# A change to a kernel

A Trainium2 kernel in raw Bass. Each change is traced through the code before it is run; then its result is given, and at the end why.

## The inputs

From the reference program:

~~~python
kernel_name = 'mk_cond_seq_d2_seqx_r4_29a394'
~~~

The reference program's inputs, by name, type and shape:

~~~text
x: float32 [16, 256, 256]
cond_2048: float32 [16, 512]
mask_BxSx1_fk1: float32 [16, 256, 1]
mask_BxS_ik0: int32 [16, 256]
L0_cond_ln_w: float32 [256]
L0_cond_ln_b: float32 [256]
L0_cond_Wq: float32 [256, 256]
L0_cond_bq: float32 [256]
L0_cond_Wk: float32 [256, 256]
L0_cond_bk: float32 [256]
L0_cond_Wv: float32 [256, 256]
L0_cond_bv: float32 [256]
L0_cond_W_emb: float32 [512, 512]
L0_cond_b_emb: float32 [512]
L0_cond_ln2_w: float32 [256]
L0_cond_ln2_b: float32 [256]
L0_cond_W_out: float32 [256, 256]
L0_cond_b_out: float32 [256]
L1_cond_norm_scale: float32 [256]
L1_cond_norm_bias: float32 [256]
L1_cond_Wq: float32 [256, 256]
L1_cond_bq: float32 [256]
L1_cond_Wk: float32 [256, 256]
L1_cond_bk: float32 [256]
L1_cond_Wv: float32 [256, 256]
L1_cond_bv: float32 [256]
L1_cond_film_emb_W: float32 [512, 512]
L1_cond_film_emb_b: float32 [512]
L1_cond_film_norm_scale: float32 [256]
L1_cond_film_norm_bias: float32 [256]
L1_cond_film_out_W: float32 [256, 256]
L1_cond_film_out_b: float32 [256]
~~~

## The kernel

This version passes the check below. Parts that the changes do not touch are left out, as marked.

~~~python
from contextlib import ExitStack
import concourse.bass as bass
from concourse import mybir
P = 128
ACT = mybir.ActivationFunctionType
ALU = mybir.AluOpType
F32 = mybir.dt.float32
F16 = mybir.dt.float16
I32 = mybir.dt.int32
AX_X = mybir.AxisListType.X
EPS = 1e-5
Z_SCALE = 256.0
W_SCALE = 64.0
G_SCALE = 64.0
QKV_SCALE = Z_SCALE * W_SCALE
G = 32
OUT_SCALE = G_SCALE * W_SCALE * 2.0
MASK0 = 1.0e6
MASK1 = 1.0e30
BIG = 3.0e38
COLUMNS = 14
class Item:
    def __init__(self, index, sequences, layers):
        self.index = index
        self.parity = index % 2
        self.exists = 0 <= index < sequences * layers
        self.layer = index // sequences
        self.sequence = index - self.layer * sequences
        self.first_two = index < 2
        self.starts_layer = index % sequences == 0
def two_layers(nc, x, cond_t, mask0_row, mask1_row, mask0_col, mask1_col, identity, indicators,
               columns, rows, w_in, w_emb, w_out, out):
    B, S, D = x.shape
    L = w_in.shape[0]
    TE = w_emb.shape[1]
    T, C, EC = S // P, D // P, TE // P
    DH = (32, 16)
    HEADS = [D // d for d in DH]
    HC = [P // d for d in DH]
    N = T * D
    W = 3 * D
    LAST = B * L
    SCALE_ON_DVE, SHIFT_ON_DVE = LAST - 2, LAST - 2
# ... lines 44 to 50 stand in the diff
    x_dram = x.rearrange("b (t p) f -> p b t f", p=P)
    out_dram = out.rearrange("b (t p) f -> p b t f", p=P)
    mask_dram = nc.dram_tensor("mask_rows", (L, B, S), F32, kind="Internal").ap()
    film_dram = nc.dram_tensor("film_rows", (L, 4 * B, P), F32, kind="Internal").ap()
    ctx = ExitStack()
    with ctx:
        def sb(name, shape, dt=F32):
            return ctx.enter_context(nc.sbuf_tensor(name, shape, dt))
        def pair(name, shape, dt=F32):
            return [sb(f"{name}{i}", shape, dt) for i in range(2)]
        def bank(name, banks=1):
            return ctx.enter_context(nc.psum_tensor(name, [P, banks * BANK], F32))
        def sem(name):
            return ctx.enter_context(nc.semaphore(name))
        x_all = sb("x_all", [P, B * N])
        ident = sb("ident", [P, P])
        head_ind = sb("head_ind", [P, sum(HC)])
        block_mask = [None, sb("block_mask1", [P, P])]
        col = sb("col", [P, L * COLUMNS])
        w_raw = [sb(f"w_raw{l}", [P, C * W]) for l in range(L)]
        wo_raw = [sb(f"wo_raw{l}", [P, C * D]) for l in range(L)]
        bo = 2 * D
        wemb = [sb(f"wemb{l}", [P, EC * 2 * D]) for l in range(L)]
        row_b = [sb(f"row_b{l}", [P, 3 * D]) for l in range(L)]
        w_hi = [sb(f"w_hi{l}", [P, C * W], F16) for l in range(L)]
        w_lo = [sb(f"w_lo{l}", [P, C * W], F16) for l in range(L)]
        lnw = [sb(f"lnw{l}", [P, C]) for l in range(L)]
        wo_hi = [sb(f"wo_hi{l}", [P, C * D], F16) for l in range(L)]
        wo_lo = [sb(f"wo_lo{l}", [P, C * D], F16) for l in range(L)]
        fold = [sb(f"fold{l}", [P, C * P]) for l in range(L)]
        kb = [sb(f"kb{l}", [P, C * P]) for l in range(L)]
        qv_row = sb("qv_row", [P, 2 * D])
        bias_row, bias_ones = sb("bias_row", [1, 2 * D]), sb("bias_ones", [1, P])
        cond = sb("cond", [P, EC * B])
        cond_s = sb("cond_s", [P, EC * G])
        film_parts, part_sum = sb("film_parts", [P, 2 * D]), sb("part_sum", [P, B])
        cond_tanh_half = sb("cond_tanh_half", [P, EC * B])
        film = [sb(f"film{l}", [P, 4 * B]) for l in range(L)]
        film_col = [sb(f"film_col{l}", [P, 4 * B]) for l in range(L)]
        film_row = [sb(f"film_row{l}", [4 * B, P]) for l in range(L)]
        v_mask = [sb(f"v_mask{l}", [P, B * T]) for l in range(L)]
        m0c = sb("m0c", [P, B * T])
        m1c = sb("m1c", [P, B * T], I32)
        m0r = sb("m0r", [B, S])
# ... lines 95 to 153 left out
        g_turned, gt_made = map(sem, ("g_turned", "gt_made"))
# ... lines 155 to 165 left out
        y_done, y_rsum_ready, y_n_ready, y_bn, y_stats_ready = map(
            sem, ("y_done", "y_rsum_ready", "y_n_ready", "y_bn", "y_stats_ready"))
        y_ve_ready, y_rstd_ready, y_z_ready, h_half_ready, h_half_late, h_late = map(
            sem, ("y_ve_ready", "y_rstd_ready", "y_z_ready", "h_half_ready", "h_half_late", "h_late"))
        h_ready, th_ready, g_ready, g_hi_ready, g_lo_ready = map(
            sem, ("h_ready", "th_ready", "g_ready", "g_hi_ready", "g_lo_ready"))
        x_plus_ready, o_done, x_new, out_out = map(sem, ("x_plus_ready", "o_done", "x_new", "out_out"))
        block = ctx.enter_context(nc.Block())
        def item(front, back):
            return Item(front - back, B, L)
        def at(j):
            return Item(j, B, L)
        def do(operation, a, *rest):
            if a.exists:
                operation(a, *rest)
# ... lines 181 to 206 left out
        def out_bank(a):
            late = (ps_eo[:, :], ps_k[:, :], ps_eq[:, :], ps_y[:, 0:BANK], ps_y[:, BANK:2 * BANK])
            return late[(a.index - LAST_OUTS) % len(late)] if a.index >= LAST_OUTS else ps_eo[:, :]
# ... lines 210 to 214 left out
        def _(sp):
# ... lines 216 to 271 left out
            def turn_g_high(a):
                j, p = a.index, a.parity
                sp.wait_ge(g_hi_ready, j + 1)
                if not a.first_two:
                    sp.wait_ge(o_done, j - 1)
                sp.dma_start_transpose(gt_hi[p][:, :].rearrange("p (m r) -> p m r", r=P), g_hi[p][:, :])\
                  .then_inc(gt_hi_in[p], 16)
            def turn_g_low(a):
                j, p = a.index, a.parity
                sp.wait_ge(g_lo_ready, j + 1)
                if not a.first_two:
                    sp.wait_ge(o_done, j - 1)
                sp.dma_start_transpose(gt_lo[p][:, :].rearrange("p (m r) -> p m r", r=P), g_lo[p][:, :])\
                  .then_inc(gt_lo_in[p], 16)
            def store(a):
                if a.layer == L - 1:
                    sp.wait_ge(x_new, a.index + 1)
                    sp.dma_start(out_dram[:, a.sequence:a.sequence + 1],
                                 sequence_of(a).rearrange("p (a t f) -> p a t f", a=1, t=T)).then_inc(out_out, 16)
            def first_steps():
                load_column_terms()
                load_k_weights()
                load_masks()
                load_qv_weights()
                store_mask_rows()
                load_bias_rows()
                mask_row(at(0))
                mask_row(at(1))
                mask_row(at(2))
                mask_row(at(3))
                store_film_rows(0)
                film_rows_of(at(0))
                turn_z_low(at(4))
                turn_z_high(at(4))
                mask_row(at(4))
                film_rows_of(at(1))
                turn_z_low(at(5))
                turn_z_high(at(5))
                mask_row(at(5))
                film_rows_of(at(2))
                mask_row(at(6))
                turn_z_low(at(6))
                turn_z_high(at(6))
                turn_g_high(at(0))
                turn_g_low(at(0))
                mask_row(at(7))
                film_rows_of(at(3))
                turn_g_high(at(1))
                turn_z_low(at(7))
                turn_z_high(at(7))
                turn_g_low(at(1))
                film_rows_of(at(4))
                turn_z_low(at(8))
                turn_z_high(at(8))
                mask_row(at(8))
                film_rows_of(at(5))
                turn_g_low(at(2))
                turn_g_high(at(2))
                turn_z_low(at(9))
                turn_z_high(at(9))
            def step(s):
                do(film_rows_of, item(s, 10))
                do(mask_row, item(s, 7))
# ... lines 335 to 342 stand in the diff
                store(at(25))
                store(at(26))
                store(at(27))
                store(at(28))
                store(at(29))
                store(at(30))
                store(at(31))
            first_steps()
            for s in range(16, 43):
                step(s)
            last_steps()
            sp.wait_ge(out_out, 16 * B)
        @block.scalar
        def _(act):
            def load(tile, source, sem):
                act.dma_start(tile, source).then_inc(sem, 16)
            def load_chunked(tile, source, chunks, sem):
                load(tile[:, :].rearrange("p (c n) -> p c n", c=chunks), source.rearrange("(c p) n -> p c n", p=P), sem)
            def load_sequences(first, n, sem):
                load(x_all[:, first * N:(first + n) * N].rearrange("p (a t f) -> p a t f", a=n, t=T),
                     x_dram[:, first:first + n], sem)
            def load_group(i):
                load_sequences(*X_GROUPS[i], x_in[i])
            def load_identity():
                load(ident[:, :], identity, ident_in)
            def load_indicators():
                load(head_ind[:, :], indicators, const_in)
            def exp_table():
                act.wait_ge(consts_made, 1)
                nc.scalar.activation(act_first[:, :], neg_half[:, :], ACT.Exp)
            def load_embedding(l, c):
                load(wemb[l][:, c * 2 * D:(c + 1) * 2 * D], w_emb[l, c * P:(c + 1) * P, :], wemb_in[l])
            def load_out_weights(l):
                load_chunked(wo_raw[l], w_out[l], C, wo_in[l])
            def load_in_weights(l):
                load_chunked(w_raw[l], w_in[l], C, wqv_in[l])
            def load_rows(l):
                load(row_b[l][:, :], rows[l].partition_broadcast(P), rows_in[l])
            def load_cond():
                load(cond[:, :], cond_t, cond_in)
                load(m0c[:, :], mask0_col, cond_in)
                load(m1c[:, :], mask1_col, cond_in)
            def cond_half_tanh():
                act.wait_ge(cond_in, 48)
                nc.scalar.activation(cond_tanh_half[:, :], cond[:, :], ACT.Tanh, scale=0.5).then_inc(cond_tanh, 1)
            def k_weights_high(l):
                for c in range(C):
                    act.wait_ge(wk_full, C * l + c + 1)
                    w = slice(c * W, c * W + D)
                    nc.scalar.activation(w_hi[l][:, w], w_raw[l][:, w], ACT.Copy).then_inc(wk_high, 1)
            def qv_weights_high(l):
                for c in range(C):
                    act.wait_ge(wqv_full, C * l + c + 1)
                    w = slice(c * W + D, (c + 1) * W)
                    nc.scalar.activation(w_hi[l][:, w], w_raw[l][:, w], ACT.Copy).then_inc(wqv_high, 1)
            def out_weights_high(l):
                act.wait_ge(wo_in[l], 16)
                nc.scalar.activation(wo_hi[l][:, :], wo_raw[l][:, :], ACT.Copy, scale=W_SCALE).then_inc(wo_hi_made, 1)
            def film_parts_copy(l):
                act.wait_ge(film_parts_done, l + 1)
                if l:
                    act.wait_ge(film_done, l)
                nc.scalar.activation(film_parts[:, :], film_part_rows, ACT.Copy).then_inc(film_parts_in, 1)
            def film_rows(l):
                act.wait_ge(film_turned_done, l + 1)
                nc.scalar.activation(film_row[l][:, :], film_turned, ACT.Copy).then_inc(film_row_ready, 1)
            def x_normalise(a):
                j, p = a.index, a.parity
                act.wait_ge(x_shift_ready, j + 1)
                if not a.first_two:
                    act.wait_ge(*z_read(j - 2))
                for t in range(T):
                    last = nc.scalar.activation(part(z[p], t), part(sequence_of(a), t), ACT.Identity,
                                                scale=x_rstd[p][:, t:t + 1], bias=x_shift[p][:, t:t + 1])
                last.then_inc(z_ready, 1)
            def z_high(a):
                j, p = a.index, a.parity
                act.wait_ge(z_ready, j + 1)
                if j - 2 >= EARLY:
                    act.wait_ge(zt_hi_in[p], z_landed(j - 2))
                    act.wait_ge(*z_read(j - 2))
                nc.scalar.activation(z_hi[p][:, :], z[p][:, :], ACT.Identity, bias=z_plus[:, 0:1]).then_inc(z_hi_ready, 1)
            def turned_z_high(a):
                j, p = a.index, a.parity
                act.wait_ge(z_turned, j + 1)
                if not a.first_two:
                    act.wait_ge(k_done, j - 1)
                    for t in range(T):
# ... lines 431 to 437 stand in the diff
                act.wait_ge(k_neg_ready, j + 1)
                if not a.first_two:
                    act.wait_ge(ekr_done, j - 1)
                    act.wait_ge(k_rsum_ready, j - 1)
                for c in range(C):
                    last = nc.scalar.activation(part(ek[p], c), part(k_neg[p], c), ACT.Exp, scale=-1.0,
                                                bias=k_neg_max[p][:, c:c + 1], accum_out=k_sum[p][:, c:c + 1])
                last.then_inc(ek_ready, 1)
            def scale_exp_k(a):
                if a.layer == 1:
                    j, p = a.index, a.parity
                    act.wait_ge(k_rsum_ready, j + 1)
                    for c in range(C):
                        last = nc.scalar.activation(part(ek[p], c), part(ek[p], c), ACT.Copy, scale=k_rsum[p][:, c:c + 1])
                    last.then_inc(ek_scaled, 1)
            def exp_k_turned(a):
                j, p = a.index, a.parity
                act.wait_ge(ekr_done, j + 1)
                if not a.first_two:
                    act.wait_ge(att_done, j - 1)
                nc.scalar.activation(ek_row[p][:, :], ps_eo[:, :], ACT.Copy).then_inc(ek_row_ready, 1)
            def v_masked(a, t):
                j, p = a.index, a.parity
                act.wait_ge(qv_done[t], j + 1)
                if a.index == 0:
                    act.wait_ge(vmask_made, 1)
                if not a.first_two:
                    act.wait_ge(att_done, j - 1)
                m = t * B + a.sequence
                nc.scalar.activation(part(v[p], t), ps_qv[:, t * BANK + D:(t + 1) * BANK], ACT.Copy,
                                     scale=v_mask[a.layer][:, m:m + 1]).then_inc(v_ready[t], 1)
            def exp_q(a):
                j, p = a.index, a.parity
                act.wait_ge(q_sub_ready, j + 1)
                if not a.first_two:
                    act.wait_ge(eqt_done, j - 1)
                nc.scalar.activation(eq[p][:, :], q_sub[p][:, :], ACT.Exp, scale=1.0 / QKV_SCALE).then_inc(eq_ready, 1)
            def exp_q_turned(a):
                j, p = a.index, a.parity
                act.wait_ge(eqt_done, j + 1)
                if not a.first_two:
                    act.wait_ge(y_done, j - 1)
                nc.scalar.activation(eq_t[p][:, :], ps_eq[:, :], ACT.Copy).then_inc(eq_t_ready, 1)
            def half_tanh(a):
# ... lines 482 to 485 left out
                elif j <= LATE:
# ... lines 487 to 490 left out
            def g_high(a):
                j, p = a.index, a.parity
                act.wait_ge(g_ready, j + 1)
                if not a.first_two:
                    act.wait_ge(gt_hi_in[p], 8 * (j - p))
                    act.wait_ge(g_lo_ready, j - 1)
                nc.scalar.activation(g_hi[p][:, :], ps_g[:, :], ACT.Copy, scale=G_SCALE).then_inc(g_hi_ready, 1)
            def first_steps():
# ... lines 499 to 568 left out
                g_high(at(0))
# ... lines 570 to 578 left out
                g_high(at(1))
# ... lines 580 to 591 left out
                g_high(at(2))
# ... lines 593 to 598 left out
            def step(s):
                do(exp_q, item(s, 6))
                if s == 17:
                    qv_weights_high(1)
                do(half_tanh, item(s, 9))
                do(v_masked, item(s, 5), 1)
                do(scale_exp_k, item(s, 5))
                if s == 15:
                    film_parts_copy(1)
                do(exp_q_turned, item(s, 6))
                if s == 19:
                    film_rows(1)
                do(g_high, item(s, 9))
                do(x_normalise, item(s, 2))
                do(z_high, item(s, 2))
                do(exp_k_turned, item(s, 5))
                do(exp_k, item(s, 4))
                do(v_masked, item(s, 4), 0)
                if s == 16:
                    k_weights_high(1)
                if s == 12:
                    out_weights_high(1)
            def last_steps():
                exp_q(at(28))
                half_tanh(at(25))
                v_masked(at(29), 1)
                g_high(at(25))
                exp_q_turned(at(28))
                scale_exp_k(at(29))
                exp_k_turned(at(29))
                exp_k(at(30))
                half_tanh(at(26))
                v_masked(at(30), 0)
                exp_q(at(29))
                v_masked(at(30), 1)
                scale_exp_k(at(30))
                g_high(at(26))
                exp_q_turned(at(29))
                exp_q(at(30))
                half_tanh(at(27))
                exp_k(at(31))
                exp_q_turned(at(30))
                exp_k_turned(at(30))
                scale_exp_k(at(31))
                v_masked(at(31), 1)
                v_masked(at(31), 0)
                exp_k_turned(at(31))
# ... lines 646 to 657 stand in the diff
            for s in range(12, 34):
                step(s)
            last_steps()
        @block.gpsimd
        def _(pool):
            pool.wait_ge(consts_made, 1)
            def indicators_in_place():
                pool.wait_ge(const_in, 16)
                first = 0
                for l in range(L):
                    for p in range(2):
                        sums = att_e[l][p][:, :].rearrange("p (c h e) -> p c h e", c=C, e=DH[l] + 1)[:, :, :, DH[l]]
                        for c in range(C):
                            last = pool.tensor_copy(sums[:, c, :], head_ind[:, first:first + HC[l]])
                    first += HC[l]
                last.then_inc(ind_made, 1)
            def k_weights_low(l):
                for c in range(C):
                    pool.wait_ge(wk_high, C * l + c + 1)
                    w = slice(c * W, c * W + D)
                    last = pool.tensor_tensor(w_lo[l][:, w], w_raw[l][:, w], w_hi[l][:, w], ALU.subtract)
                last.then_inc(wk_ready[l], 1)
            def qv_weights_low(l):
                for c in range(C):
                    pool.wait_ge(wqv_high, C * l + c + 1)
                    w = slice(c * W + D, (c + 1) * W)
                    last = pool.tensor_tensor(w_lo[l][:, w], w_raw[l][:, w], w_hi[l][:, w], ALU.subtract)
                last.then_inc(wqv_ready[l], 1)
            def x_variance(a):
                if a.index >= X_VAR_ON_DVE:
                    j = a.index
                    pool.wait_ge(x_stats_ready, j + 1)
                    pool.wait_ge(x_rstd_ready, j - 1)
                    x_variance_of(a, pool).then_inc(x_ve_ready, 1)
            def x_power(a):
                j, p = a.index, a.parity
                pool.wait_ge(*varied(j))
                if not a.first_two:
                    pool.wait_ge(z_ready, j - 1)
                pool.tensor_tensor(x_rstd[p][:, :], x_ve[p][:, :], neg_half[:, :], ALU.pow).then_inc(x_rstd_ready, 1)
            def y_power(a):
                j, p = a.index, a.parity
                pool.wait_ge(y_ve_ready, j + 1)
                if not a.first_two:
# ... lines 702 to 834 left out
        def _(dve):
# ... lines 836 to 929 left out
            def x_statistics(a):
# ... lines 931 to 933 left out
                if a.layer == 1:
                    dve.wait_ge(x_new, j - B + 1)
# ... lines 936 to 1042 left out
            def y_sums(a):
                _, sums, r = y_views(a)
                if not a.first_two:
                    dve.wait_ge(y_n_ready, a.index - 1)
                dve.wait_ge(y_done, a.index + 1)
                vec.reciprocal(r, sums).then_inc(y_rsum_ready, 1)
            def y_divide(a):
# ... lines 1050 to 1055 left out
                vec.tensor_tensor(y_n[p][:, :].rearrange("p (t h d) -> p t h d", t=T, d=DH[l]), y,
                                  r.unsqueeze(3).to_broadcast([P, T, HEADS[l], DH[l]]), ALU.mult).then_inc(y_n_ready, 1)
            def y_statistics(a):
                j, p = a.index, a.parity
                dve.wait_ge(y_n_ready, j + 1)
# ... lines 1061 to 1100 left out
            def gate(a):
                j, p = a.index, a.parity
                dve.wait_ge(th_ready, j + 1)
                g = z[p][:, :] if j >= LATE else ps_g[:, :]
                if j - 2 >= LATE:
                    dve.wait_ge(g_turned, j - LATE - 1)
                vec.scalar_tensor_tensor(g, ps_g[:, :], 1.0, h[p][:, :], ALU.add, ALU.mult).then_inc(g_ready, 1)
            def g_low(a):
                j, p = a.index, a.parity
                dve.wait_ge(g_hi_ready, j + 1)
                if not a.first_two:
                    dve.wait_ge(gt_lo_in[p], 8 * (j - p))
                vec.scalar_tensor_tensor(g_lo[p][:, :], ps_g[:, :], G_SCALE, g_hi[p][:, :], ALU.mult, ALU.subtract)\
                   .then_inc(g_lo_ready, 1)
            def residual(a):
                j, p = a.index, a.parity
                dve.wait_ge(o_done, j + 1)
                dve.wait_ge(x_plus_ready, j + 1)
                vec.scalar_tensor_tensor(sequence_of(a), out_bank(a), 1.0 / OUT_SCALE, sequence_of(a),
                                         ALU.mult, ALU.add).then_inc(x_new, 1)
            constants()
            def first_steps():
# ... lines 1123 to 1214 left out
                g_low(at(0))
# ... lines 1216 to 1224 left out
                g_low(at(1))
# ... lines 1226 to 1236 left out
                z_low(at(8))
                k_sums(at(6))
                y_aggregate(at(4))
            def step(s):
                do(att_scale, item(s, 5))
                do(y_variance, item(s, 6))
                if s > B + 4:
                    do(x_offset, item(s, 1))
                if s == 8:
                    k_weights(1)
                if s == 22:
                    out_weights_low(1)
                if s == 16:
                    film_columns(1)
                do(gate, item(s, 8))
                do(q_maximum, item(s, 4))
                if s <= B + 4:
                    do(x_offset, item(s, 1))
                if s == 8:
                    qv_bias_row(1)
                do(residual, item(s, 10))
                do(q_shift, item(s, 4))
                do(g_low, item(s, 8))
                do(k_shift, item(s, 3))
                do(y_sums, item(s, 5))
                do(x_statistics, item(s, 0))
                do(y_divide, item(s, 5))
                do(x_aggregate, item(s, 0))
                do(y_statistics, item(s, 5))
                if s == 9:
                    qv_weights(1)
                do(k_sums, item(s, 3))
                do(y_aggregate, item(s, 5))
                do(z_low, item(s, 1))
            def last_steps():
                y_variance(at(29))
                gate(at(27))
                q_maximum(at(31))
                att_scale(at(30))
                q_shift(at(31))
                g_low(at(27))
                residual(at(25))
                att_scale(at(31))
# ... lines 1280 to 1286 stand in the diff
                y_aggregate(at(30))
                y_divide(at(31))
                y_variance(at(30))
                film_scale(at(30))
                y_statistics(at(31))
                gate(at(29))
                y_aggregate(at(31))
# ... lines 1294 to 1300 stand in the diff
                residual(at(28))
                gate(at(31))
                residual(at(29))
                residual(at(30))
                residual(at(31))
            first_steps()
            for s in range(10, 35):
                step(s)
            last_steps()
        @block.tensor
        def _(pe):
            mm, turn = nc.tensor.matmul, nc.tensor.transpose
            PARTS_BEFORE_QV_ROWS = (0, 1)
            Y_BEFORE_PARTS = (0, 9)
            FILMS_BEFORE_K_ROWS = (0, 1)
            TURNS_BEFORE_K_ROWS = (0, 1)
            K_ROWS_BEFORE_FILM = (1, 2)
            TURNS_BEFORE_FILM = (0, 1)
            FILMS_BEFORE_TURN = (1, 2)
            K_ROWS_BEFORE_TURN = (1, 2)
            Y_BEFORE_K_ROWS = (0, 3)
            Y_BEFORE_QV_ROWS = (0, 3)
            Y_BEFORE_FILM = (0, 11)
            Y_BEFORE_TURN = (0, 13)
            def k_weight_rows(l):
                pe.wait_ge(wk_in[0] if l == 0 else wqv_in[l], 16)
                pe.wait_ge(fold_ready, l + 1)
                if l == 0:
                    pe.wait_ge(ident_in, 16)
                else:
                    pe.wait_ge(wk_full, C * l)
                if FILMS_BEFORE_K_ROWS[l]:
                    pe.wait_ge(film_made, FILMS_BEFORE_K_ROWS[l])
                if TURNS_BEFORE_K_ROWS[l]:
                    pe.wait_ge(film_row_ready, TURNS_BEFORE_K_ROWS[l])
                if Y_BEFORE_K_ROWS[l]:
                    pe.wait_ge(y_n_ready, Y_BEFORE_K_ROWS[l])
                for c in range(C):
                    mm(k_weight_row, part(fold[l], c, P), w_raw[l][:, c * W:c * W + D], start=(c == 0), stop=False)
                for d in range(C):
                    last = mm(part(k_weight_row, d, P), part(kb[l], d, P), ident[:, :], start=False, stop=(d == C - 1))
                last.then_inc(k_rows_done, 1)
            def qv_weight_rows(l):
                pe.wait_ge(wqv_in[l], 16)
# ... lines 1345 to 1349 left out
                if Y_BEFORE_QV_ROWS[l]:
                    pe.wait_ge(y_n_ready, Y_BEFORE_QV_ROWS[l])
# ... lines 1352 to 1359 left out
            def film_products(l):
# ... lines 1361 to 1368 left out
                if Y_BEFORE_PARTS[l]:
                    pe.wait_ge(y_n_ready, Y_BEFORE_PARTS[l])
                for c in range(EC):
                    last = mm(film_part_rows[c * G:(c + 1) * G], cond_s[:, c * G:(c + 1) * G],
                              wemb[l][:, c * 2 * D:(c + 1) * 2 * D], start=True, stop=True, tile_position=(0, c * G))
                last.then_inc(film_parts_done, 1)
            def film_part_sums(l):
                pe.wait_ge(film_parts_in, l + 1)
                pe.wait_ge(part_sum_made, 1)
                if K_ROWS_BEFORE_FILM[l]:
                    pe.wait_ge(wk_full, C * K_ROWS_BEFORE_FILM[l])
                if TURNS_BEFORE_FILM[l]:
                    pe.wait_ge(film_row_ready, TURNS_BEFORE_FILM[l])
                elif l:
                    pe.wait_ge(film_made, l)
                if Y_BEFORE_FILM[l]:
                    pe.wait_ge(y_n_ready, Y_BEFORE_FILM[l])
                for e in range(2 * C):
                    last = mm(film_sums[:, e * B:(e + 1) * B], film_parts[:, e * P:(e + 1) * P], part_sum[:, :],
                              start=True, stop=True)
                last.then_inc(film_done, 1)
            def turn_film(l):
                pe.wait_ge(film_col_ready, l + 1)
                if l == 0:
                    pe.wait_ge(ident_in, 16)
                if FILMS_BEFORE_TURN[l]:
                    pe.wait_ge(film_made, FILMS_BEFORE_TURN[l])
                if K_ROWS_BEFORE_TURN[l]:
                    pe.wait_ge(wk_full, C * K_ROWS_BEFORE_TURN[l])
                if Y_BEFORE_TURN[l]:
                    pe.wait_ge(y_n_ready, Y_BEFORE_TURN[l])
                turn(film_turned, film_col[l][:, :], ident[:, :]).then_inc(film_turned_done, 1)
            def turn_z(a):
                j, p = a.index, a.parity
                pe.wait_ge(z_ready, j + 1)
                if j == 0:
                    pe.wait_ge(ident_in, 16)
                else:
                    pe.wait_ge(zt_lo_made, j)
                for t in range(T):
                    for c in range(C):
                        n = t * D + c * P
                        last = turn(ps_g[:, n:n + P], z[p][:, n:n + P], ident[:, :])
                last.then_inc(z_turned, 1)
            def turn_g(a):
                j, p = a.index, a.parity
                pe.wait_ge(g_ready, j + 1)
                if j - 2 < LATE:
# ... lines 1417 to 1422 stand in the diff
                        last = turn(turned_g_bank(a)[:, n:n + P], z[p][:, n:n + P], ident[:, :])
                last.then_inc(g_turned, 1)
            def wait_for_turned_z(a):
                j, p = a.index, a.parity
                if j < EARLY:
                    pe.wait_ge(zt_hi_made, j + 1)
                    pe.wait_ge(zt_lo_made, j + 1)
                else:
                    pe.wait_ge(zt_hi_in[p], z_landed(j))
                    pe.wait_ge(zt_lo_in[p], z_landed(j))
            def project_k(a):
                j, p, l = a.index, a.parity, a.layer
                wait_for_turned_z(a)
                if a.starts_layer:
                    pe.wait_ge(wk_ready[l], 1)
                if j > 0:
                    pe.wait_ge(k_neg_ready, j)
                for d in range(C):
                    n = 0
                    for c in range(C):
                        for w, zz in ((w_hi, zt_hi), (w_hi, zt_lo), (w_lo, zt_hi)):
                            last = mm(part(ps_k, d).rearrange("p (t s) -> p t s", t=T),
                                      w[l][:, c * W + d * P:c * W + (d + 1) * P],
                                      zz[p][:, :].rearrange("p (t c s) -> p t c s", t=T, c=C)[:, :, c, :],
                                      start=(n == 0), stop=(n == 3 * C - 1))
                            n += 1
                last.then_inc(k_done, 1)
            def project_qv(a, t):
                j, p, l = a.index, a.parity, a.layer
                wait_for_turned_z(a)
                if a.starts_layer:
                    pe.wait_ge(wqv_ready[l], 1)
                if j > 0:
                    pe.wait_ge(q_sub_ready, j)
                n = 0
                for c in range(C):
                    for zz, w in ((zt_hi, w_hi), (zt_hi, w_lo), (zt_lo, w_hi)):
                        last = mm(part(ps_qv, t, BANK), zz[p][:, (t * C + c) * P:(t * C + c + 1) * P],
                                  w[l][:, c * W + D:(c + 1) * W], start=(n == 0), stop=(n == 3 * C - 1))
                        n += 1
                last.then_inc(qv_done[t], 1)
            def turn_exp_k(a, bank_before):
                j, p = a.index, a.parity
                if a.layer == 0:
                    pe.wait_ge(ek_ready, j + 1)
                else:
                    pe.wait_ge(ek_scaled, j - B + 1)
                if bank_before.exists:
                    pe.wait_ge(x_new, bank_before.index + 1)
                elif j > 0:
                    pe.wait_ge(ek_row_ready, j)
                for t in range(T):
                    for c in range(C):
                        last = turn(ps_eo[:, t * D + c * P:t * D + (c + 1) * P],
                                    ek[p][:, c * S + t * P:c * S + (t + 1) * P], ident[:, :])
                last.then_inc(ekr_done, 1)
            def out_products(a):
                j, p, l = a.index, a.parity, a.layer
                pe.wait_ge(gt_hi_in[p], 8 * (j - p) + 16)
                pe.wait_ge(gt_lo_in[p], 8 * (j - p) + 16)
                for t in range(T):
                    n = 0
                    for c in range(C):
                        for gg, w in ((gt_hi, wo_hi), (gt_hi, wo_lo), (gt_lo, wo_hi)):
                            last = mm(part(out_bank(a), t), gg[p][:, (t * C + c) * P:(t * C + c + 1) * P], part(w[l], c),
                                      start=(n == 0), stop=(n == 3 * C - 1))
                            n += 1
                last.then_inc(o_done, 1)
            def project_out(a, bank_before):
                j, l = a.index, a.layer
                if a.starts_layer:
                    pe.wait_ge(wo_ready, l + 1)
                if bank_before.exists:
                    pe.wait_ge(ek_row_ready, bank_before.index + 1)
                else:
                    pe.wait_ge(x_new, j)
                out_products(a)
            def project_last_out(a):
                j, l = a.index, a.layer
                late = j - LAST_OUTS
                if late == 0:
# ... lines 1504 to 1519 stand in the diff
                                  start=(c == 0), stop=(c == C - 1))
                last.then_inc(o_done, 1)
            def turn_exp_q(a, bank_before):
                j, p = a.index, a.parity
                pe.wait_ge(eq_ready, j + 1)
                if bank_before.exists:
                    pe.wait_ge(att_e_ready, bank_before.index + 1)
                elif j > 0:
                    pe.wait_ge(eq_t_ready, j)
                for c in range(C):
                    for t in range(T):
                        last = turn(ps_eq[:, c * S + t * P:c * S + (t + 1) * P],
                                    eq[p][:, t * D + c * P:t * D + (c + 1) * P], ident[:, :])
                last.then_inc(eqt_done, 1)
            def attend(a, bank_before):
                j, p, l = a.index, a.parity, a.layer
                pe.wait_ge(ek_row_ready, j + 1)
                for t in range(T):
                    pe.wait_ge(v_ready[t], j + 1)
                if bank_before.exists:
                    pe.wait_ge(eq_t_ready, bank_before.index + 1)
                elif j > 0:
                    pe.wait_ge(att_e_ready, j)
                left, right = (ek_row, v) if l == 0 else (v, ek_row)
                for c in range(C):
                    for t in range(T):
                        for u in range(P // G):
                            tile = slice(t * D + c * P + u * G, t * D + c * P + (u + 1) * G)
                            last = mm(ps_eq[u * G:(u + 1) * G, c * G:(c + 1) * G], left[p][:, tile], right[p][:, tile],
                                      start=(t == 0), stop=(t == T - 1), tile_position=(0, u * G))
                last.then_inc(att_done, 1)
            def attention_out(a):
                j, p, l = a.index, a.parity, a.layer
                E = HC[l] * (DH[l] + 1)
                pe.wait_ge(eq_t_ready, j + 1)
                pe.wait_ge(att_e_ready, j + 1)
                if j == 0:
                    pe.wait_ge(ind_made, 1)
                else:
                    pe.wait_ge(y_n_ready, j)
                for n in range(L):
                    if j == Y_BEFORE_K_ROWS[n]:
                        pe.wait_ge(wk_full, C * (n + 1))
# ... lines 1563 to 1640 left out
                project_k(at(8))
                attention_out(at(6))
                turn_exp_k(at(7), at(1))
                project_qv(at(8), 0)
                project_qv(at(8), 1)
                attend(at(7), at(6))
                project_out(at(2), at(7))
                turn_exp_q(at(7), at(7))
                project_k(at(9))
                attention_out(at(7))
                turn_exp_k(at(8), at(2))
                project_qv(at(9), 0)
                project_out(at(3), at(8))
                attend(at(8), at(7))
                project_qv(at(9), 1)
                turn_exp_q(at(8), at(8))
            def step(s):
                do(project_k, item(s, 3))
                do(attention_out, item(s, 5))
                do(turn_exp_k, item(s, 4), item(s, 10))
                do(project_qv, item(s, 3), 0)
                if s == 17:
                    turn_film(1)
                if s == 15:
                    film_part_sums(1)
                do(attend, item(s, 4), item(s, 5))
                do(project_qv, item(s, 3), 1)
                if s == 13:
                    film_products(1)
                do(project_out, item(s, 9), item(s, 4))
                do(turn_exp_q, item(s, 4), item(s, 4))
            def last_steps():
                project_k(at(31))
                attention_out(at(29))
                turn_exp_k(at(30), at(24))
                turn_exp_q(at(30), at(-1))
                project_qv(at(31), 1)
                project_qv(at(31), 0)
                turn_exp_k(at(31), at(-1))
                attend(at(30), at(30))
                project_last_out(at(25))
                attend(at(31), at(-1))
                attention_out(at(30))
                turn_exp_q(at(31), at(31))
# ... lines 1685 to 1693 stand in the diff
            first_steps()
            for s in range(13, 34):
                step(s)
            last_steps()
def kernel(**inputs):
    import numpy as np
    import concourse.bacc as bacc
    from concourse.bass_utils import run_bass_kernel_spmd as run
    f = {n: np.asarray(a) for n, a in inputs.items()}
    P, B, S = 128, f["x"].shape[0], f["x"].shape[1]
    names = [dict(lw="L0_cond_ln_w", lb="L0_cond_ln_b", q="L0_cond_Wq", bq="L0_cond_bq", k="L0_cond_Wk", bk="L0_cond_bk",
                  v="L0_cond_Wv", bv="L0_cond_bv", e="L0_cond_W_emb", be="L0_cond_b_emb", l2w="L0_cond_ln2_w",
                  l2b="L0_cond_ln2_b", o="L0_cond_W_out", bo="L0_cond_b_out"),
             dict(lw="L1_cond_norm_scale", lb="L1_cond_norm_bias", q="L1_cond_Wq", bq="L1_cond_bq", k="L1_cond_Wk",
                  bk="L1_cond_bk", v="L1_cond_Wv", bv="L1_cond_bv", e="L1_cond_film_emb_W", be="L1_cond_film_emb_b",
                  l2w="L1_cond_film_norm_scale", l2b="L1_cond_film_norm_bias", o="L1_cond_film_out_W",
                  bo="L1_cond_film_out_b")]
    def column(a):
        return a.reshape(-1, P).T
    def head_indicators():
        return np.concatenate([np.arange(P)[:, None] // d == np.arange(P // d)[None, :] for d in (32, 16)], 1)
    arrays = {
        "x": f["x"],
        "cond_t": f["cond_2048"].T.reshape(-1, P, B).transpose(1, 0, 2).reshape(P, -1),
        "mask0_row": f["mask_BxSx1_fk1"].reshape(B, S),
        "mask1_row": f["mask_BxS_ik0"],
        "mask0_col": f["mask_BxSx1_fk1"].reshape(B, S // P, P).transpose(2, 1, 0).reshape(P, -1),
        "mask1_col": f["mask_BxS_ik0"].reshape(B, S // P, P).transpose(2, 1, 0).reshape(P, -1),
        "identity": np.eye(P, dtype=np.float32),
        "indicators": head_indicators().astype(np.float32),
        "columns": np.concatenate([np.concatenate([column(f[n[i]]) for i in ("lw", "lb", "bk", "be", "l2w", "l2b")], 1)
                                   for n in names], 1),
        "rows": np.stack([np.concatenate([f[n[i]] for i in ("bq", "bv", "bo")]) for n in names]),
        "w_in": np.stack([np.concatenate([f[n[i]] for i in ("k", "q", "v")], 1) for n in names]),
        "w_emb": np.stack([f[n["e"]] for n in names]),
        "w_out": np.stack([f[n["o"]] for n in names]),
    }
    arrays = {n: np.ascontiguousarray(a) for n, a in arrays.items()}
    nc = bacc.Bacc("TRN2", target_bir_lowering=False, num_devices=1)
    aps = {n: nc.dram_tensor(f"in_{n}", a.shape, mybir.dt.from_np(a.dtype), kind="ExternalInput").ap()
           for n, a in arrays.items()}
    out = nc.dram_tensor("out_0", f["x"].shape, F32, kind="ExternalOutput").ap()
    two_layers(nc, out=out, **aps)
    r = run(nc, [{f"in_{n}": a for n, a in arrays.items()}], core_ids=[0])
    return r.results[0]["out_0"]
~~~

## The check

Each version is built for the chip and then run in the instruction-level simulator with its race detector on. The run must end, and the outputs must be finite and agree with the reference within bounds. A version can fail by a data race, a semaphore race, a deadlock, NaN or inf, wrong values, a read of memory that it has not written, or a refusal by the build. The simulator fills memory that was never written with NaN and refuses most reads of bytes that still belong to an earlier tile.

## Change 1, to the kernel above

~~~diff
--- before.py
+++ after.py
@@ -44,7 +44,7 @@
     LAST_OUTS = LAST - 7
     X_VAR_ON_DVE = 4
     EARLY = 4
-    LATE = LAST - 2
+    LATE = LAST - 4
     X_GROUPS = tuple((i, 1) for i in range(4)) + tuple((i, 2) for i in range(4, B, 2))
     BANK = 512
     assert T == 2 and C == 2 and L == 2
@@ -335,8 +335,9 @@
                 if s == 24:
                     store_film_rows(1)
                 do(store, item(s, 18))
-                do(turn_g_high, item(s, 13))
-                do(turn_g_low, item(s, 13))
+                if s - 13 < LATE:
+                    do(turn_g_high, item(s, 13))
+                    do(turn_g_low, item(s, 13))
                 do(turn_z_high, item(s, 6))
                 do(turn_z_low, item(s, 6))
             def last_steps():
@@ -431,7 +432,10 @@
                         act.wait_ge(qv_done[t], j - 1)
                 nc.scalar.activation(zt_hi[p][:, :], ps_g[:, :], ACT.Identity, bias=z_plus[:, 0:1]).then_inc(zt_hi_made, 1)
             def turned_g(a):
-                act.wait_ge(g_turned, a.index - LATE + 1)
+                j = a.index
+                act.wait_ge(g_turned, j - LATE + 1)
+                if j - 2 >= LATE:
+                    act.wait_ge(o_done, j - 1)
                 nc.scalar.activation(gt[a.parity], turned_g_bank(a), ACT.Copy, scale=G_SCALE * W_SCALE).then_inc(gt_made, 1)
             def exp_k(a):
                 j, p = a.index, a.parity
@@ -646,12 +650,12 @@
                 g_high(at(27))
                 half_tanh(at(28))
                 exp_q(at(31))
-                g_high(at(28))
                 exp_q_turned(at(31))
                 half_tanh(at(29))
-                g_high(at(29))
                 half_tanh(at(30))
                 half_tanh(at(31))
+                turned_g(at(28))
+                turned_g(at(29))
                 turned_g(at(30))
                 turned_g(at(31))
             first_steps()
@@ -1280,7 +1284,6 @@
                 gate(at(28))
                 y_sums(at(30))
                 y_divide(at(30))
-                g_low(at(28))
                 y_statistics(at(30))
                 residual(at(26))
                 y_sums(at(31))
@@ -1294,7 +1297,6 @@
                 residual(at(27))
                 y_variance(at(31))
                 film_scale(at(31))
-                g_low(at(29))
                 film_shift(at(30))
                 gate(at(30))
                 film_shift(at(31))
@@ -1417,6 +1419,8 @@
                     pe.wait_ge(q_sub_ready, LAST)
                     for t in range(T):
                         pe.wait_ge(v_ready[t], LAST)
+                else:
+                    pe.wait_ge(gt_made, j - LATE - 1)
                 for t in range(T):
                     for c in range(C):
                         n = t * D + c * P
@@ -1504,16 +1508,17 @@
                     pe.wait_ge(ek_row_ready, LAST)
                 elif late == 1:
                     pe.wait_ge(k_neg_ready, LAST)
-                elif late == 2:
+                else:
                     pe.wait_ge(att_e_ready, LAST)
                     pe.wait_ge(eq_t_ready, LAST)
-                else:
-                    pe.wait_ge(y_n_ready, LAST)
                 out_products(a)
             def project_turned_out(a):
                 j, p, l = a.index, a.parity, a.layer
                 pe.wait_ge(gt_made, j - LATE + 1)
-                pe.wait_ge(x_new, j - 4)
+                if j - 5 >= LAST_OUTS:
+                    pe.wait_ge(x_new, j - 4)
+                else:
+                    pe.wait_ge(y_n_ready, LAST)
                 for t in range(T):
                     for c in range(C):
                         last = mm(part(out_bank(a), t), gt[p][:, (t * C + c) * P:(t * C + c + 1) * P], part(wo_raw[l], c, D),
@@ -1685,9 +1690,11 @@
                 project_last_out(at(26))
                 attention_out(at(31))
                 project_last_out(at(27))
-                project_last_out(at(28))
+                turn_g(at(28))
+                project_turned_out(at(28))
                 turn_g(at(30))
-                project_last_out(at(29))
+                turn_g(at(29))
+                project_turned_out(at(29))
                 turn_g(at(31))
                 project_turned_out(at(30))
                 project_turned_out(at(31))
~~~

### Trace

1. The hunks in order, with LAST = 32 (16 sequences, 2 layers) and LAST_OUTS = 25.
 - `LATE` goes from 30 to 28.
 - SP: `turn_g_high` and `turn_g_low` are skipped for items 28 and 29.
 - ACT `turned_g`: gains `o_done >= j - 1` when `j - 2 >= LATE`; it touches `gt[p]` and `turned_g_bank`.
 - ACT `last_steps`: `g_high(28)` and `g_high(29)` go; `turned_g(28)` and `turned_g(29)` come after `half_tanh(31)`.
 - DVE: `g_low(28)` and `g_low(29)` go.
 - PE `turn_g`: an else branch waits `gt_made >= j - LATE - 1`.
 - PE `project_last_out`: the branch for late 3 and above goes; `project_turned_out` chooses between an `x_new` wait and a `y_n_ready` wait.
 - PE `last_steps`: the order becomes turn_g(28), project_turned_out(28), turn_g(30), turn_g(29), project_turned_out(29), turn_g(31), then projections 30 and 31.

2. SP counts. The loop runs s = 16..42, so s - 13 reaches 29, and the guard keeps items up to 27. `out_products(27)` waits `gt_hi_in[1] >= 8*(27-1)+16 = 224`. Odd items 1..27 are 14 transposes, 14*16 = 224. For item 26 the target is 8*26+16 = 224, and even items 0..26 are 14 as well. Both counts are met.

3. Removed `g_high` and `g_low` for 28 and 29. Do later waits need their increments? `g_hi_ready` and `g_lo_ready` now end at 28. `half_tanh` has the visible branch `elif j <= LATE:`, but its body is left out. Printed users of those counters are `g_high`, `g_low` and the SP turns, all for items below 28 now. Nothing printed asks for 29.

4. Output banks. `out_bank(28)` has index 3, `ps_y[:, 0:BANK]`; 29 has index 4, the second `ps_y` bank; 30 has index 5 % 5 = 0, `ps_eo`; 31 has index 1, `ps_k`. For 28 and 29, j - 5 is 23 and 24, below 25, so the wait is `y_n_ready >= 32`, which covers the last divide out of `ps_y`. For 30 the wait is `x_new >= 26`, residual(25) having read `ps_eo`; for 31 it is `x_new >= 27`, residual(26) having read `ps_k`. `project_last_out(27)` is late 2, `ps_eq`, and keeps the waits `att_e_ready` and `eq_t_ready` at 32. The bank reuse is ordered.

5. The new early write of `z[0]` by gate(28): can ACT or PE still be reading z of item 30? `z_high(30)` and `x_normalise(30)` are issued on ACT in `step(32)`, and gate(28) waits `th_ready >= 29`, an increment of `half_tanh(28)`, later on that queue. The Trainium skill calls the ScalarE queue strict FIFO. `z_low(30)` is earlier on DVE itself, and before gate(28) DVE has waited in `k_shift(30)` for `k_done`, which follows `z_low(30)` through `z_lo_ready` and `zt_lo_in`. The same holds for item 31 and gate(29). No reader of the old z is exposed here.

6. Progress up to the first new turn. gate(28) gives `g_ready = 29`, so turn_g(28) runs and `g_turned = 1`. ACT reaches turned_g(28) only after half_tanh(31), which needs film_shift(31) on DVE, which follows gate(30). gate(30) has `if j - 2 >= LATE: dve.wait_ge(g_turned, j - LATE - 1)`, so `g_turned >= 1`, already met. residual(27) before it needs `o_done >= 28`, given by project_last_out(27), ahead of turn_g(28) on PE. ACT then makes `gt_made = 1`, PE runs project_turned_out(28), and `o_done` becomes 29. No cycle shows in the printed lines.

7. Next on PE is turn_g(30). It waits `g_ready >= 31`, met by gate(30), and `gt_made >= 30 - 28 - 1 = 1`, met. It increments `g_turned` from 1 to 2. At that moment turn_g(29) has not been issued. Do users of value 2 mean turn_g(29)?

8. The first user is ACT: turned_g(29) waits `g_turned, j - LATE + 1` = 29 - 28 + 1 = 2. Its extra wait applies only when j - 2 >= 28, so not for 29. It therefore starts after turn_g(30) and reads `turned_g_bank(29)`, which turn_g(29) is only about to write. The definition of `turned_g_bank` is left out, but whichever bank it gives for item 29, turn_g(29) writes it with `turn(turned_g_bank(a)[:, n:n + P], z[p][:, n:n + P], ident[:, :])`. Does any wait of turn_g(29) hold it behind that ACT read? Its waits are `g_ready >= 30` and, since 27 < 28, the first-branch waits (`q_sub_ready`, `v_ready` among them); its else branch is not taken. The PE write and the ACT read of the same PSUM bank are unordered.

9. The second user is DVE: gate(31) waits `g_turned >= 31 - 28 - 1 = 2` and writes `z[1]`. Its predecessors are residual(28), with `o_done >= 29`, and `th_ready >= 32`. Both come before or independently of turn_g(29): o_done 29 comes from project_turned_out(28), and th_ready 32 from half_tanh(31), already done before turned_g(28). turn_g(29) reads `z[1]`, written by gate(29). Nothing places this read before the write of gate(31). That is a second race, in SBUF; item 29 could be turned from item 31's data.

10. Is this instead a semaphore race? All increments of `g_turned` come from PE `turn_g` instructions, and the Trainium skill states that matmuls complete in program order. The value 2 is always given by turn_g(30), so the wait is met deterministically, by the wrong item. The fault is in the data accesses.

11. The remaining places. turned_g(30) waits `g_turned >= 3` and `o_done >= 29`, the reader of `gt[0]` for 28 finished. turned_g(31) waits `g_turned >= 4` and `o_done >= 30`. turn_g(31) waits `gt_made >= 2`, which only certifies the premature copy of item 29. project_turned_out(29) waits `gt_made >= 2`, met by that copy, so no stop appears. The bank held old finite contents from earlier products as far as the waits suggest, so wrong values would follow as a consequence if the run were allowed to end.

12. Forecast. The turn of item 30 placed before that of item 29 shifts the meaning of `g_turned == 2`. This leaves turned_g(29) against turn_g(29) in PSUM, and gate(31) against turn_g(29) on `z[1]`, with no order. The missing order is present on every schedule, and the race detector should report it before the final comparison. Wrong values rank second; no deadlock was found.

Verdict before the run: it fails with a data race (chance of passing: 3 in 100).

### Result

The version failed with a data race.

~~~text
RaceCondition: Single-core race (core 0)
WRITE(z1) without proper synchronization with prior op READ(z1) which is PE instruction #2060, but this WRITE is only synchronized with PE instructions through #2059.
Prior Instruction I-7482 :  PE Matmult wait:S[v1_ready]>=32 out=[dt.float32@ps_qv_set+512:[[1024, 128], [1, 128]]] in=[dt.float32@ident_set:[[128, 128], [1, 128]], dt.float32@z1_set:[[512, 128], [1, 128]]] start_tensor_calc=True stop_tensor_calc=True is_transpose=True tile_size=(128, 128) tile_position=(0, 0) 
Current Instruction I-4612 : DVE TensorScalarPtr wait:S[g_turned]>=2 out=[dt.float32@z1_set:[[512, 128], [1, 512]]] in=[dt.float32@ps_g_set:[[512, 128], [1, 512]], 1, dt.float32@h1_set:[[512, 128], [1, 512]]] op0=AluOpType.add reverse0=False op1=AluOpType.mult reverse1=False apply_transpose=False is_tensor_scalar_addr=False is_scalar_tensor_tensor=True is_tensor_tensor_scan=False negate_second_output=False  update:S[g_ready]++1
~~~

## Trying a fix

Step 9 found it: I-4612 is gate(31), waiting `g_turned` >= 2, and I-7482, PE #2060, belongs to turn_g(29), reading `z1`; turn_g(30) supplies value 2. Restoring ascending turn order makes 2 mean item 29, also curing step 8's bank race.

~~~diff
--- before.py
+++ after.py
@@ -1693,6 +1693,6 @@
                 turn_g(at(28))
                 project_turned_out(at(28))
+                turn_g(at(29))
                 turn_g(at(30))
-                turn_g(at(29))
                 project_turned_out(at(29))
                 turn_g(at(31))
~~~

With turns 28, 29, 30, 31 in order, values 1 to 4 of `g_turned` match their items, so gate(31) and turned_g(29) both follow turn_g(29). That turn needs only gate(29), earlier on DVE than gate(30), so no new cycle appears, and every total is unchanged. The remaining risk is a second fault in the left-out definitions of `gt`, `turned_g_bank` or `half_tanh`, which the first report could have hidden. Chance of passing: 88 in 100.

The patched version passed the check.

The run confirms that ascending turns remove the reported race and end with accepted values; the patched version was not run on a chip. The patch cures the fault and gives up only the start of item 30's turn ahead of item 29's. "That turn needs only gate(29)" is false: turn_g(29) also has `pe.wait_ge(q_sub_ready, LAST)` and the `v_ready` waits. The conclusion stands, because turn_g(28), earlier on PE, makes the same waits. No other place needs mending in the printed lines.

## Why change 1 failed

The deciding rule comes from the code: `g_turned` is incremented only by `turn_g` on PE, so a wait for a count of n on it certifies the nth increment in issue order and names no item. Before the change `LATE` was 30, so only items 30 and 31 were turned, in that order, and `gate` wrote each `z` buffer once. `gate(31)` then had no earlier turn to wait for.

A chip is exposed too. The Trainium skill's architecture page says engines run in parallel and synchronise only through semaphores, so item 29 could be transposed from item 31's data (not run).

The trace in hindsight. The forecast was right. Step 9 decided it and named the reported pair; step 7 found the shifted count. `half_tanh(31)` is done before turned_g(28) on ACT, as step 9 says, but it is not already done before turn_g(28). By step 6's own chain, whose link from `half_tanh(31)` to film_shift(31) rests on a left-out body, it needs film_shift(31), which follows gate(30) on DVE, and gate(30) waits `g_turned >= 1`, the increment of turn_g(28). The finding stands, because `th_ready >= 32` still does not depend on turn_g(29). Recounts hold: 14*16 = 224, waits of 2 for both turned_g(29) and gate(31), and `x_new` waits of 26 and 27.

Step 8's race, turned_g(29) against turn_g(29) in PSUM, follows from the waits but is not in the message; the patched version lacks it, since value 2 there is turn_g(29). The message shows ps_qv as the bank that step 8 left open. Step 11's "old finite contents" rests on unseen lines and was not run. The result reports a race, not a deadlock, in line with step 6.

To carry over. When a change adds or reorders instructions that increment one shared counter, list the increments in the new issue order and check that each wait of the form item-minus-base can be met only after the increment of the item it is meant for, for the readers of the result and for the writers that reuse the source buffer.
